# A change to a kernel

A Trainium2 kernel in raw Bass. Each change is traced through the code before it is run; then its result is given, and at the end why.

## The kernel

This version passes the check below. Parts that the changes do not touch are left out, as marked.

~~~python
import concourse.bass as bass
from concourse import mybir
from contextlib import ExitStack, contextmanager
F32 = mybir.dt.float32
BF16 = mybir.dt.bfloat16
I32 = mybir.dt.int32
ALU = mybir.AluOpType
ACT = mybir.ActivationFunctionType
AX = mybir.AxisListType
P = 128
B, L, D = 8, 512, 128
T = L // P
NT = B * T
H, HD = 16, 8
# ... lines 15 to 19 left out
HH = H // 2
VW = 32
class Chain:
    def __init__(self, eng, sem, base=0):
        self.eng, self.sem, self.base, self.n = eng, sem, base, 0
    def add(self, ins):
        ins.then_inc(self.sem, 1)
# ... lines 27 to 32 stand in the diff
            return own.enter_context(nc.sbuf_tensor(name, shape, dt))
        def ps(name, shape, dt=F32):
            return own.enter_context(nc.psum_tensor(name, shape, dt))
        def sem(name):
            return nc.alloc_semaphore(name)
        E = A["gW"].shape[1]
# ... lines 39 to 41 left out
        xn_t = sb("xn_t", [P, 2, T, D], F32)
# ... lines 43 to 49 stand in the diff
        wqk = sb("wqk", [P, 2, D], F32)
# ... lines 51 to 61 left out
        x_in = [sem(f"x_in{u}") for u in range(2)]
# ... lines 63 to 69 stand in the diff
        vg_kept = sem("vg_kept")
        qk_out = [sem(f"qk_out{u}") for u in range(2)]
        x_d = A["x"].rearrange("b (t p) d -> b p t d", p=P)
        block = own.enter_context(nc.Block())
        @block.sync
        def _(sp):
# ... lines 76 to 89 left out
            def store_qk(i, u):
                b = i * 2 + u
                sp.wait_ge(part3, b + 1)
                for n, dst in ((0, R["q_dram"]), (1, R["k_dram"])):
                    sp.dma_start(dst[bass.ds(b, 1)].rearrange("o c p t -> (o p) c t"), qk_p[:, u, n]).then_inc(qk_out[u], 16)
            load_x(0, 0, True)
            load_x(0, 1, True)
            with sp.Fori(1, B // 2) as i:
# ... lines 98 to 111 stand in the diff
            nc.gpsimd.affine_select(out=ident[:], in_=ident[:], compare_op=ALU.not_equal, fill=1.0, base=0,
                                    pattern=[[-1, P]], channel_multiplier=1).then_inc(ident_set, 1)
            for n, stacks in enumerate((R["qs"], R["ks"])):
                nc.gpsimd.memset(stacks[:].bitcast(F32), 0.0).then_inc(stacks_zero, 1)
# ... lines 116 to 126 left out
                    nc.gpsimd.tensor_tensor(R["acc"][:, rows, :], x_t[:, u], xn_t[:, u], ALU.add).then_inc(kept, 1)
                    nc.gpsimd.tensor_copy(R["xn"][:, rows, :], xn_t[:, u]).then_inc(kept, 1)
                    pool.wait_ge(T_kept, b + 1)
                    nc.gpsimd.tensor_copy(R["xnT"][:, bass.ds(b * L, L)], xT_t[:, u]).then_inc(kept, 1)
# ... lines 131 to 205 left out
                        last = nc.tensor.transpose(p_T[:, t * P:(t + 1) * P], xn_t[:, u, t], R["ident"][:])
# ... lines 207 to 217 left out
def attention(nc, ctx, A, R):
    with ExitStack() as own:
        def sb(name, shape, dt):
            return own.enter_context(nc.sbuf_tensor(name, shape, dt))
        def ps(name, shape, dt=F32):
            return own.enter_context(nc.psum_tensor(name, shape, dt))
        def sem(name):
            return nc.alloc_semaphore(name)
# ... lines 226 to 231 left out
        at = sb("at", [P, 2, H, T, HD], F32)
# ... lines 233 to 249 left out
        b_dve_r = sem("b_dve_r")
# ... lines 251 to 257 stand in the diff
        LOADS = 2 * len(ROW_RUNS) * 16
        q_v = R["q_dram"].rearrange("b c (p h) t -> b c p (h t)", p=HD)
        k_v = R["k_dram"].rearrange("b c (p h) t -> b c p (h t)", p=HD)
        block = own.enter_context(nc.Block())
        @block.sync
        def _(sp):
# ... lines 264 to 283 left out
            for u in range(2):
# ... lines 285 to 290 stand in the diff
                sp.wait_ge(at_done, b * 4 + 4)
# ... lines 292 to 295 left out
            def batch(b, u, first=False, maxima=True, stacks=True):
                for hf in range(2):
                    if stacks:
                        sp.wait_ge(pv_done, b * UNITS + (hf + 1) * (UNITS // 2))
                        stack(b + 2, u, hf)
                    if maxima:
                        place_max(b + 1, 1 - u, hf, b * 2 + 3 + hf)
                reshape_out(b, u, first)
            for u in range(2):
                batch(u, u, first=True)
            with sp.Fori(1, B // 2 - 1) as i:
                for u in range(2):
# ... lines 308 to 313 stand in the diff
            nc.gpsimd.tensor_copy(R["identb"][:], R["ident"][:]).then_inc(identb_set, 1)
# ... lines 315 to 320 left out
            def batch(b, u, more):
                rows = bass.ds(b * T, T)
                pool.wait_ge(at_in, b * 16 + 16)
                nc.gpsimd.tensor_tensor(R["acc"][:, rows, :], R["acc"][:, rows, :], att[:, u], ALU.add).then_inc(added, 1)
                if more:
                    place_v(b + 2, u)
# ... lines 327 to 337 stand in the diff
                h, t = n // T, n % T
# ... lines 339 to 379 left out
                    last = nc.tensor.transpose(p_m[:, t * P:(t + 1) * P], os_t[:, t::T], R["ident"][:])
# ... lines 381 to 425 left out
        def _(act):
            def batch(b, first):
                for w in range(UNITS):
                    for x in range(2):
                        act.wait_ge(st_done, b * (2 * UNITS) + 2 * w + x + 1)
                        if x == 0 and not (first and w < 2):
                            act.wait_ge(pv_done, b * UNITS + w - 1)
                        nc.scalar.activation(pr[:, w % 2, 2 * x:2 * x + 2], p_st[:, x], ACT.Exp).then_inc(exp_done, 1)
            batch(0, True)
            with act.Fori(1, B) as b:
                batch(b, False)
# ... lines 437 to 519 left out
def route(nc, ctx, R, tag, w, E, K, TILES):
    gate, slot, chosen, owner = R[tag + "gate"], R[tag + "slot"], R[tag + "chosen"], R[tag + "owner"]
    with ExitStack() as own:
        def sb(name, shape, dt=F32):
            return own.enter_context(nc.sbuf_tensor(tag + name, shape, dt))
        def sem(name):
            return nc.alloc_semaphore(tag + name)
        e_no = sb("e_no", [P, NT, E])
        t_rows = sb("t_rows", [P, E, NT])
        tile_no = sb("tile_no", [P, TILES, E])
# ... lines 530 to 535 left out
        pick = sb("pick", [P, K, NT, E])
# ... lines 537 to 541 left out
        tiles = sb("tiles", [P, E])
        cum = sb("cum", [P, E])
        base = sb("base", [P, E])
# ... lines 545 to 551 stand in the diff
        tables, chain, picked_set, counted = sem("tables"), sem("chain"), sem("picked_set"), sem("counted")
        block = own.enter_context(nc.Block())
# ... lines 554 to 566 left out
        def _(pe):
            pe.wait_ge(tables, 7)
            pe.wait_ge(picked_set, 1)
            nc.tensor.matmul(p_rank[:], below[:], picked[:], start=True, stop=True)
            nc.tensor.matmul(p_total[:], ones[:], picked[:], start=True, stop=True).then_inc(counted, 1)
        @block.vector
        def _(dve):
            steps = Chain(dve, chain)
            def step(ins):
                steps.add(ins)
                steps.settle()
# ... lines 578 to 604 left out
            step(stt(out=place[:], in0=base[:].unsqueeze(2).to_broadcast([P, E, NT]), scalar=float(P), in1=place[:],
                     op0=ALU.mult, op1=ALU.add))
            for k in range(K):
# ... lines 608 to 615 stand in the diff
        def sem(name):
            return nc.alloc_semaphore(name)
        top = own.enter_context(nc.sbuf_tensor("r_top", [P, 3, NT], F32))
        logits, weights = R["logits"], R["weights"]
        chain, shifted, expd = sem("r_chain"), sem("r_shifted"), sem("r_expd")
        block = own.enter_context(nc.Block())
# ... lines 622 to 624 left out
        def _(dve):
# ... lines 626 to 633 left out
            steps.settle()
            nc.vector.tensor_tensor(weights[:], weights[:], by_row(top[:, 2]), ALU.mult)
        @block.scalar
# ... lines 637 to 705 stand in the diff
    C1 = N1 // P
    CF = W2.shape[1] // E
    owner = R[tag + "owner"]
    GROUPS = TILES // GROUP
    with ExitStack() as own:
        def sb(name, shape, dt=F32):
            return own.enter_context(nc.sbuf_tensor(tag + name, shape, dt))
        def sem(name):
            return nc.alloc_semaphore(tag + name)
        xs = sb("xs", [P, 3, GROUP, D])
        xT = sb("xT", [P, 2, GROUP * P])
        w1 = sb("w1t", [P, GROUP, N1])
        w2 = sb("w2t", [P, 3, GROUP, CF, D])
# ... lines 719 to 727 left out
        x_turned, x_kept, w1_kept, w2_kept, h_done, sil_done, hid_done, y_done, y_kept = (
            sem(n) for n in ("x_turned", "x_kept", "w1_kept", "w2_kept", "h_done", "sil_done", "hid_done", "y_done", "y_kept"))
        t_in = table_in.rearrange("(j p) d -> p j d", p=P)
        t_out = table_out.rearrange("(j p) d -> p j d", p=P)
        block = own.enter_context(nc.Block())
        def all_groups(eng, group, lo=0, hi=GROUPS):
# ... lines 734 to 767 left out
                    last = nc.tensor.transpose(p_x[:, n * P:(n + 1) * P], xs[:, u % 3, n], R["ident"][:])
# ... lines 769 to 865 left out
def expert_biases(nc, ctx, A, R, E):
    CF, CS = A["rb1"].shape[1] // P, A["sb1"].shape[1] // P
    with ExitStack() as own:
        rows = own.enter_context(nc.sbuf_tensor("b_rows", [E * CF + CS, P], F32))
        p_b = own.enter_context(nc.psum_tensor("p_b", [P, E * CF + CS], F32))
        b_in, b_turned, w_in = (nc.alloc_semaphore(n) for n in ("b_in", "b_turned", "sw_in"))
        g_set = nc.alloc_semaphore("g_set")
        block = own.enter_context(nc.Block())
        @block.sync
        def _(sp):
            sp.dma_start(rows[0:E * CF], A["rb1"].rearrange("e (c p) -> (e c) p", p=P)).then_inc(b_in, 16)
            sp.dma_start(rows[E * CF:], A["sb1"].rearrange("o (c p) -> (o c) p", p=P)).then_inc(b_in, 16)
            sp.dma_start(R["b2"][0:E], A["rb2"]).then_inc(w_in, 16)
            sp.dma_start(R["b2"][E:E + 1], A["sb2"]).then_inc(w_in, 16)
            sp.dma_start(R["sw1"][:], A["sW1"].rearrange("o p f -> (o p) f")).then_inc(w_in, 16)
            sp.dma_start(R["sw2"][:], A["sW2"].rearrange("o (c p) d -> (o p) c d", p=P)).then_inc(w_in, 16)
            sp.wait_ge(w_in, 64)
        @block.tensor
        def _(pe):
            pe.wait_ge(b_in, 32)
            n = E * CF + CS
            nc.tensor.transpose(p_b[:], rows[:], R["ident"][0:n, 0:n]).then_inc(b_turned, 1)
        @block.vector
        def _(dve):
            nc.vector.memset(R["gates"][:, :, E], 1.0).then_inc(g_set, 1)
# ... lines 891 to 897 stand in the diff
        def sb(name, shape, dt=F32):
            return own.enter_context(nc.sbuf_tensor("s_" + name, shape, dt))
        def sem(name):
            return nc.alloc_semaphore("s_" + name)
# ... lines 902 to 906 left out
# ... lines 907 to 913 stand in the diff
# ... lines 914 to 920 left out
                    last = nc.tensor.transpose(p_g[:, t * P:(t + 1) * P], gs[:, t], R["ident"][:])
# ... lines 922 to 941 left out
        def _(act):
            def batch(b, u, first):
                for c in range(CS):
                    act.wait_ge(h_done, b * CS + c + 1)
                    if c == 0 and not first:
                        act.wait_ge(o_done, b - 1)
                    nc.scalar.activation(hs[:, u, c], p_h[:, c], ACT.Gelu, bias=R["b1T"][:, S0 + c:S0 + c + 1]).then_inc(hs_done, 1)
            for u in range(2):
                batch(u, u, True)
            with act.Fori(1, B // 2) as i:
                for u in range(2):
                    batch(i * 2 + u, u, False)
# ... lines 954 to 996 left out
NS = 16
DR = 128
def norm_and_mix(nc, ctx, A, R):
    E = A["w_router"].shape[0]
    with ExitStack() as own:
        def sb(name, shape, dt=F32):
            return own.enter_context(nc.sbuf_tensor("m_" + name, shape, dt))
        def sem(name):
            return nc.alloc_semaphore("m_" + name)
# ... lines 1006 to 1012 left out
        minus_half = sb("minus_half", [P, T])
        xc = sb("xc", [P, T, D])
        sq = sb("sq", [P, T, D])
        stat = sb("stat", [P, 2, 4, T])
        xs = sb("xs", [P, 2, T, D])
        xn_t = sb("xn_t", [P, 2, T, D])
        hn = sb("hn", [P, T, D])
# ... lines 1020 to 1025 stand in the diff
        w_in, r_turned, r_kept, wtap_set, set_up = sem("w_in"), sem("r_turned"), sem("r_kept"), sem("wtap_set"), sem("set_up")
        x_kept, chain, var_done, rstd_done, xn_done, hn_done, h_ready, added = (
            sem("x_kept"), sem("chain"), sem("var_done"), sem("rstd_done"), sem("xn_done"), sem("hn_done"), sem("h_ready"), sem("added"))
        x_turned, xT_kept, h_turned, hT_kept, g_done, g_kept, c_done, c_kept, copied = (
            sem("x_turned"), sem("xT_kept"), sem("h_turned"), sem("hT_kept"), sem("g_done"), sem("g_kept"), sem("c_done"), sem("c_kept"), sem("copied"))
        block = own.enter_context(nc.Block())
        LOADS = 16 * (6 + NC)
        @block.sync
        def _(sp):
# ... lines 1035 to 1042 left out
            sp.wait_ge(w_in, LOADS)
        @block.gpsimd
        def _(pool):
# ... lines 1046 to 1064 stand in the diff
            for k in range(TAPS):
# ... lines 1066 to 1072 stand in the diff
                def rstd(n):
# ... lines 1074 to 1081 stand in the diff
                dve.wait_ge(hn_done, b + 1)
                steps.add(nc.vector.tensor_tensor(hn[:], hn[:], nw[:, 0].unsqueeze(1).to_broadcast([P, T, D]), ALU.mult))
                steps.settle()
                nc.vector.tensor_tensor(h_t[:, u], hn[:], nw[:, 1].unsqueeze(1).to_broadcast([P, T, D]), ALU.add).then_inc(h_ready, 1)
                dve.wait_ge(g_done, b + 1)
                nc.vector.tensor_copy(R["logits2"][:, bass.ds(b * T, T), :], p_g[:]).then_inc(g_kept, 1)
# ... lines 1088 to 1096 left out
            nc.tensor.transpose(p_g[:].rearrange("p t e -> p (t e)")[:, 0:E], rrows[:], R["ident"][0:E, 0:E]).then_inc(r_turned, 1)
# ... lines 1098 to 1105 left out
                    last = nc.tensor.transpose(p_T[:, 0, t * P:(t + 1) * P], xn_t[:, u, t], R["ident"][:])
# ... lines 1107 to 1111 left out
                    last = nc.tensor.transpose(p_T[:, 1, t * P:(t + 1) * P], h_t[:, u, t], R["ident"][:])
# ... lines 1113 to 1159 left out
def step_sizes(nc, ctx, A, R):
    with ExitStack() as own:
        def sb(name, shape, dt=F32):
            return own.enter_context(nc.sbuf_tensor("d_" + name, shape, dt))
        def sem(name):
            return nc.alloc_semaphore("d_" + name)
        BC = 2 * NS
# ... lines 1167 to 1171 left out
        first = sb("first", [3 * BC, L], BF16)
# ... lines 1173 to 1175 left out
        z_pos = sb("z_pos", [P, NC, L])
        z_ln = sb("z_ln", [P, NC, L])
        p_dr = own.enter_context(nc.psum_tensor("d_p_dr", [P, L], F32))
        p_bc = own.enter_context(nc.psum_tensor("d_p_bc", [3 * BC, L], F32))
        p_z = own.enter_context(nc.psum_tensor("d_p_z", [P, NC, L], F32))
# ... lines 1181 to 1186 stand in the diff
        def _(sp):
            sp.dma_start(xpw[:], A["x_proj_w"].rearrange("(c p) n -> p c n", p=P)).then_inc(w_in, 16)
            sp.dma_start(dtw[:], A["dt_proj_w"]).then_inc(w_in, 16)
            for c in range(NC):
                sp.dma_start(dtb[:, c:c + 1], A["dt_proj_b"][c * P:(c + 1) * P].unsqueeze(1)).then_inc(w_in, 16)
        @block.gpsimd
# ... lines 1193 to 1201 stand in the diff
            pe.wait_ge(bcw_set, 1)
            def batch(b, is_first):
                tok = bass.ds(b * L, L)
# ... lines 1205 to 1222 left out
            with pe.Fori(1, B) as b:
# ... lines 1224 to 1229 stand in the diff
                act.wait_ge(z_done, b + 1)
                if not is_first:
                    act.wait_ge(d_done, b)
# ... lines 1233 to 1246 left out
        def _(dve):
            dve.wait_ge(a_exp, 1)
            nc.vector.tensor_scalar(R["A_neg"][:], R["A_neg"][:], -1.0, None, ALU.mult)
            def batch(b, is_first):
# ... lines 1251 to 1260 left out
                dve.wait_ge(split, b * 4 + 2)
                nc.vector.tensor_copy(first[BC:2 * BC], rest[BC:2 * BC])
                nc.vector.tensor_copy(first[2 * BC:], rest[2 * BC:]).then_inc(split, 1)
# ... lines 1264 to 1272 stand in the diff
            return own.enter_context(nc.sbuf_tensor("y_" + name, shape, dt))
# ... lines 1274 to 1280 stand in the diff
        du = sb("du", [P, 2, NC, L])
# ... lines 1282 to 1287 left out
        p_b = own.enter_context(nc.psum_tensor("y_p_b", [P, 2, L], F32))
# ... lines 1289 to 1296 stand in the diff
        LOADS = 16 * (1 + NC)
        def on_pool(n, c):
            return (n, c) != (NS - 1, 1)
# ... lines 1300 to 1308 left out
        def _(sp):
            sp.dma_start(opw[:], A["out_proj_w"].rearrange("(c p) d -> p c d", p=P)).then_inc(w_in, 16)
            for c in range(NC):
# ... lines 1312 to 1323 stand in the diff
                    pool.wait_ge(b_kept, b * NS + n + 1)
                    for c in range(NC):
                        if on_pool(n, c):
                            if not (first and n < 2):
                                pool.wait_ge(h_done, b * NS * NC + (n - 2) * NC + c + 1)
                            nc.gpsimd.tensor_tensor(dbu[:, n % 2, c], du[:, u, c], bs[:, n % 2], ALU.mult).then_inc(dbu_done, 1)
            batch(0, 0, True)
            batch(1, 1, False)
            with pool.Fori(1, B // 2) as i:
                for u in range(2):
                    batch(i * 2 + u, u, False)
# ... lines 1335 to 1341 stand in the diff
                    if n == 1:
                        pe.wait_ge(dbu_dve, b * N_DVE)
                nc.tensor.matmul(p_b[:, n % 2], pick[:, n], R["bc"][:, bass.ds(b * L, L)], start=True, stop=True).then_inc(b_done, 1)
# ... lines 1345 to 1353 left out
                    nc.tensor.matmul(p_y[:, c], R["ident"][:], hc[:, n % 2, c], start=n == 0, stop=n == NS - 1).then_inc(y_sum, 1)
# ... lines 1355 to 1388 left out
            def step(b, u):
                nc.scalar.activation(dl[:, u], R["delta"][:, :, bass.ds(b * L, L)], ACT.Copy).then_inc(dl_done, 1)
# ... lines 1391 to 1416 left out
        def _(dve):
# ... lines 1418 to 1422 left out
                nc.vector.tensor_tensor(du[:, u], R["delta"][:, :, tok], R["u"][:, :, tok], ALU.mult).then_inc(du_done, 1)
# ... lines 1424 to 1479 left out
            batch(B - 1, 1, False, after=False)
# ... lines 1481 to 1498 stand in the diff
    with ExitStack() as own:
        def sb(name, shape, dt=F32):
# ... lines 1501 to 1506 stand in the diff
        hid = sb("hid", [P, 2, CF, L])
        p_w = own.enter_context(nc.psum_tensor("v_p_w", [P, 2, CF, P], F32))
        p_h = own.enter_context(nc.psum_tensor("v_p_h", [P, 2, CF, L], F32))
# ... lines 1510 to 1521 stand in the diff
# ... lines 1522 to 1525 left out
                    last = nc.tensor.transpose(p_w[:, 0, c], raw[:, m, c], R["ident"][:])
# ... lines 1527 to 1534 left out
                        last = nc.tensor.matmul(p_h[:, m, c], wT[:, m, c], R["xnT"][:, tok], start=True, stop=True)
# ... lines 1536 to 1548 left out
            with pe.Fori(1, B // 2) as i:
                for u in range(2):
                    hidden(i * 2 + u, False)
# ... lines 1552 to 1557 stand in the diff
                    act.wait_ge(hid_done, b)
                nc.scalar.activation(sil[:], p_h[:, 0], ACT.Silu).then_inc(sil_done, 1)
            batch(0, True)
            with act.Fori(1, B) as b:
# ... lines 1562 to 1567 stand in the diff
            def batch(b, u, first):
                dve.wait_ge(up_done, b + 1)
                dve.wait_ge(sil_done, b + 1)
                if not first:
                    dve.wait_ge(o_done, b - 1)
                nc.vector.tensor_tensor(hid[:, u], sil[:], p_h[:, 1], ALU.mult).then_inc(hid_done, 1)
                dve.wait_ge(o_done, b + 1)
                rows = R["acc"][:, bass.ds(b * T, T), :]
                nc.vector.tensor_tensor(rows, rows, p_o[:, u], ALU.add).then_inc(o_added, 1)
            for u in range(2):
                batch(u, u, True)
# ... lines 1579 to 1599 stand in the diff
        block = own.enter_context(nc.Block())
        @block.sync
        def _(sp):
            sp.dma_start(out.rearrange("b (t p) d -> p (b t) d", p=P), R["acc"][:]).then_inc(stored, 16)
            sp.wait_ge(stored, 16)
@contextmanager
def signals_of_a_part(nc):
    before = nc.snapshot_sems()
# ... lines 1608 to 1610 left out
def two_layers(nc, A, out):
    E0, K0, E1 = A["gW"].shape[1], 3, A["w_router"].shape[0]
    tiles0, tiles1 = whole(most_tiles(K0 * B * L, E0)), whole(most_tiles(B * L, E1))
    CF0, CS = A["rb1"].shape[1] // P, A["sb1"].shape[1] // P
    def dram(name, shape, dt=F32):
        return nc.dram_tensor(name, shape, dt).ap()
    with ExitStack() as ctx:
        R = {}
        def keep(scope, name, shape, dt=F32, tag="sb"):
            R[name] = scope.enter_context(nc.sbuf_tensor(name + "_" + tag, shape, dt))
# ... lines 1621 to 1623 left out
        for tag, E, K, tiles in (("a", E0, K0, tiles0), ("b", E1, 1, tiles1)):
            keep(ctx, tag + "gate", [P, K, NT])
            keep(ctx, tag + "slot", [P, K, NT], I32)
            keep(ctx, tag + "chosen", [P, NT, E])
            keep(ctx, tag + "owner", [P, tiles], I32)
            R[tag + "table"] = dram(tag + "_table", [tiles * P, D])
# ... lines 1630 to 1684 stand in the diff
_INS = {
# ... lines 1686 to 1711 left out
~~~

## The check

Each version is built for the chip and then run in the instruction-level simulator with its race detector on. The run must end, and the outputs must be finite and agree with the reference within bounds. A version can fail by a data race, a semaphore race, a deadlock, NaN or inf, wrong values, a read of memory that it has not written, or a refusal by the build. The simulator fills memory that was never written with NaN and refuses most reads of bytes that still belong to an earlier tile.

## Change 1, to the kernel above

~~~diff
--- before.py
+++ after.py
@@ -27,6 +27,19 @@
         self.n += 1
     def settle(self):
         self.eng.wait_ge(self.sem, self.base + self.n)
+def scatter_rows(nc, R, tag, slot, tiles, sent):
+    for t in tiles:
+        for k in range(slot.shape[1]):
+            nc.gpsimd.indirect_dma_start(
+                out=R[tag + "table"], out_offset=bass.IndirectOffsetOnAxis(ap=slot[:, k, t:t + 1], axis=0),
+                in_=R["xn"][:, t], in_offset=None).then_inc(sent, 16)
+def gather_rows(nc, R, tag, slot, b, got, arrived):
+    K = slot.shape[1]
+    for t in range(T):
+        for k in range(K):
+            nc.gpsimd.indirect_dma_start(
+                out=got[:, t * K + k], out_offset=None, in_=R[tag + "answers"],
+                in_offset=bass.IndirectOffsetOnAxis(ap=slot[:, k, b * T + t:b * T + t + 1], axis=0)).then_inc(arrived, 16)
 def norm_and_project(nc, ctx, A, R):
     with ExitStack() as own:
         def sb(name, shape, dt):
@@ -43,7 +56,8 @@
         xT_t = sb("xT_t", [P, 2, L], F32)
         stat = sb("stat", [P, 2, 4, T], F32)
         minus_half = sb("minus_half", [P, T], F32)
-        qk_f = sb("qk_f", [P, 2, 2, L], F32)
+        zeros = sb("zeros", [P, D], F32)
+        qk_f = R["aw1"][:].rearrange("p e f -> p (e f)")[:, 0:4 * L].rearrange("p (u n t) -> p u n t", u=2, n=2)
         qk_r = sb("qk_r", [P, 2, 2, L], F32)
         qk_p = sb("qk_p", [P, 2, 2, 3, L], BF16)
         wqkv = sb("wqkv", [P, 3 * D], F32)
@@ -63,7 +77,7 @@
         xc_done, sq_done, xn_done, a_dve = sem("xc_done"), sem("sq_done"), sem("xn_done"), sem("a_dve")
         T_done, T_kept, q_done, k_done, vg_done = sem("T_done"), sem("T_kept"), sem("q_done"), sem("k_done"), sem("vg_done")
         part1, rest1, part2, part3 = sem("part1"), sem("rest1"), sem("part2"), sem("part3")
-        stacks_zero = sem("stacks_zero")
+        stacks_zero, zeros_set = sem("stacks_zero"), sem("zeros_set")
         half_set, w_turned = sem("half_set"), sem("w_turned")
         a_act, rstd_done = sem("a_act"), sem("rstd_done")
         kept = sem("kept")
@@ -98,14 +112,21 @@
                 for u in range(2):
                     load_x(i, u, False)
                     store_qk(i - 1, u)
+            sp.wait_ge(zeros_set, 1)
+            for table in (R["atable"], R["btable"]):
+                n = table.shape[0] // P
+                sp.dma_start(table.rearrange("(p a) d -> p a d", p=P),
+                             zeros[:].unsqueeze(1).to_broadcast([P, n, D])).then_inc(R["cleared"], 16)
             for u in range(2):
                 store_qk(B // 2 - 1, u)
             for u in range(2):
                 sp.wait_ge(qk_out[u], 32 * (B // 2))
+            sp.wait_ge(R["cleared"], 32)
         @block.gpsimd
         def _(pool):
             ident = R["ident"]
             nc.gpsimd.memset(minus_half[:], -0.5).then_inc(half_set, 1)
+            nc.gpsimd.memset(zeros[:], 0.0).then_inc(zeros_set, 1)
             pool.wait_ge(half_set, 1)
             nc.gpsimd.memset(ident[:], 0.0).then_inc(ident_set, 1)
             pool.wait_ge(ident_set, 1)
@@ -251,7 +272,7 @@
         b_dve, parts_done, nmT_done, nmT_kept, nm_out = (
             sem("b_dve"), sem("parts_done"), sem("nmT_done"), sem("nmT_kept"), sem("nm_out"))
         nm_in = [sem(f"nm_in{h}") for h in range(2)]
-        identb_set = sem("identb_set")
+        identb_set, scattered, loaded = sem("identb_set"), sem("scattered"), sem("aloaded")
         UNITS = 4 * T
         SCORES = H * T
         ROW_RUNS = [(0, 3), (3, 5), (5, 6)]
@@ -285,6 +306,7 @@
                 sp.dma_start(ks[SR:MR, u], ones[:].unsqueeze(1).to_broadcast([3, H, L])).then_inc(ones_in, 16)
             for h in range(2):
                 place_max(0, 0, h, 1 + h)
+            load_first(sp, R, "a", A["rW1"], loaded)
             def reshape_out(b, u, first):
                 if not first:
                     sp.wait_ge(added, b - 1)
@@ -308,6 +330,7 @@
                     batch(i * 2 + u, u)
             batch(B - 2, 0, stacks=False)
             batch(B - 1, 1, maxima=False, stacks=False)
+            sp.wait_ge(loaded, 16)
         @block.gpsimd
         def _(pool):
             nc.gpsimd.memset(ones[:], 1.0).then_inc(ones_set, 1)
@@ -327,11 +350,17 @@
             pool.wait_ge(va_zero, 2)
             place_v(0, 0)
             place_v(1, 1)
-            with pool.Fori(0, B // 2 - 1) as i:
+            cuts = [0, NT // 2, 3 * NT // 4, NT]
+            scatter_rows(nc, R, "a", R["aslot"], range(cuts[0], cuts[1]), scattered)
+            for u in range(2):
+                batch(u, u, True)
+                scatter_rows(nc, R, "a", R["aslot"], range(cuts[u + 1], cuts[u + 2]), scattered)
+            with pool.Fori(1, B // 2 - 1) as i:
                 for u in range(2):
                     batch(i * 2 + u, u, True)
             for u in range(2):
                 batch(B - 2 + u, u, False)
+            pool.wait_ge(scattered, 16 * R["aslot"].shape[1] * NT)
         @block.tensor
         def _(pe):
             def max_scores(b, u, n, first=False):
@@ -545,7 +574,6 @@
         place = sb("place", [P, E, NT])
         prod = sb("prod", [P, NT, E])
         slot_f = sb("slot_f", [P, K, NT])
-        passed = sb("passed", [P, TILES, E])
         owner_f = sb("owner_f", [P, TILES])
         p_rank = own.enter_context(nc.psum_tensor(tag + "p_rank", [P, E, NT], F32))
         p_total = own.enter_context(nc.psum_tensor(tag + "p_total", [P, E, NT], F32))
@@ -608,8 +636,8 @@
                 step(tt(prod[:], pick[:, k], place[:].rearrange("p e t -> p t e"), ALU.mult))
                 step(nc.vector.tensor_reduce(slot_f[:, k], prod[:], AX.X, ALU.add))
             step(nc.vector.tensor_copy(slot[:], slot_f[:]))
-            step(tt(passed[:], tile_no[:], cum[:].unsqueeze(1).to_broadcast([P, TILES, E]), ALU.is_ge))
-            step(nc.vector.tensor_reduce(owner_f[:], passed[:], AX.X, ALU.add))
+            step(tt(tile_no[:], tile_no[:], cum[:].unsqueeze(1).to_broadcast([P, TILES, E]), ALU.is_ge))
+            step(nc.vector.tensor_reduce(owner_f[:], tile_no[:], AX.X, ALU.add))
             step(nc.vector.tensor_scalar(owner[:], owner_f[:], float(E - 1), None, ALU.min))
 def softmax_weights(nc, ctx, R, E):
     with ExitStack() as own:
@@ -637,69 +665,20 @@
         def _(act):
             act.wait_ge(shifted, 1)
             nc.scalar.activation(weights[:], weights[:], ACT.Exp).then_inc(expd, 1)
-def scatter_rows(nc, ctx, tag, slot, rows, K, table):
-    with ExitStack() as own:
-        sent = nc.alloc_semaphore(tag + "sent")
-        block = own.enter_context(nc.Block())
-        @block.gpsimd
-        def _(pool):
-            for t in range(NT):
-                for k in range(K):
-                    nc.gpsimd.indirect_dma_start(
-                        out=table, out_offset=bass.IndirectOffsetOnAxis(ap=slot[:, k, t:t + 1], axis=0),
-                        in_=rows[:, t], in_offset=None).then_inc(sent, 16)
-            pool.wait_ge(sent, 16 * K * NT)
-def gather_rows(nc, ctx, R, tag, slot, K, table):
-    gate = R[tag + "gate"] if K > 1 else None
-    DEPTH = 4
-    with ExitStack() as own:
-        got = own.enter_context(nc.sbuf_tensor(tag + "got", [P, DEPTH, K, D], F32))
-        arrived = [nc.alloc_semaphore(tag + f"arrived{n}") for n in range(DEPTH)]
-        taken = nc.alloc_semaphore(tag + "taken")
-        block = own.enter_context(nc.Block())
-        @block.gpsimd
-        def _(pool):
-            for t in range(NT):
-                if t >= DEPTH:
-                    pool.wait_ge(taken, K * (t - DEPTH + 1))
-                for k in range(K):
-                    nc.gpsimd.indirect_dma_start(
-                        out=got[:, t % DEPTH, k], out_offset=None, in_=table,
-                        in_offset=bass.IndirectOffsetOnAxis(ap=slot[:, k, t:t + 1], axis=0)).then_inc(arrived[t % DEPTH], 16)
-        @block.vector
-        def _(dve):
-            for t in range(NT):
-                dve.wait_ge(arrived[t % DEPTH], 16 * K * (t // DEPTH + 1))
-                for k in range(K):
-                    acc, row = R["acc"][:, t], got[:, t % DEPTH, k]
-                    if k:
-                        dve.wait_ge(taken, K * t + k)
-                    if gate is None:
-                        ins = nc.vector.tensor_tensor(acc, acc, row, ALU.add)
-                    else:
-                        ins = nc.vector.scalar_tensor_tensor(out=acc, in0=row, scalar=gate[:, k, t:t + 1], in1=acc,
-                                                             op0=ALU.mult, op1=ALU.add)
-                    ins.then_inc(taken, 1)
 GROUP = 4
 def whole(tiles):
     return -(-tiles // GROUP) * GROUP
 PER_LOAD = 4
-def load_experts(sp, R, tag, w1_d, w2_d, loaded):
+def load_first(sp, R, tag, w1_d, loaded):
     sp.dma_start(R[tag + "w1"][:], w1_d.rearrange("e p f -> p e f")).then_inc(loaded, 16)
+def load_second(sp, R, tag, w2_d, loaded):
     E, C = w2_d.shape[0], w2_d.shape[1] // P
-    for lo in range(0, E, PER_LOAD):
+    starts = range(0, E, PER_LOAD)
+    for lo in starts:
         hi = min(lo + PER_LOAD, E)
         sp.dma_start(R[tag + "w2"][:, lo * C:hi * C],
                      w2_d[lo:hi].rearrange("e (c p) d -> p (e c) d", p=P)).then_inc(loaded, 16)
-def expert_loads(E):
-    return 16 + 16 * len(range(0, E, PER_LOAD))
-def load_phase(nc, R, tag, w1, w2):
-    loaded = nc.alloc_semaphore(tag + "loaded")
-    with nc.Block() as block:
-        @block.sync
-        def _(sp):
-            load_experts(sp, R, tag, w1, w2, loaded)
-            sp.wait_ge(loaded, expert_loads(w1.shape[0]))
+    return len(starts)
 def expert_tiles(nc, R, tag, TILES, E, table_in, table_out, gated):
     W1, W2 = R[tag + "w1"], R[tag + "w2"]
     N1 = W1.shape[2]
@@ -891,7 +870,7 @@
             nc.vector.tensor_tensor(R["gates"][:, :, 0:E], R["achosen"][:], R["weights"][:], ALU.mult).then_inc(g_set, 1)
             dve.wait_ge(b_turned, 1)
             nc.vector.tensor_copy(R["b1T"][:], p_b[:])
-def shared_expert(nc, ctx, R, E):
+def shared_expert(nc, ctx, A, R, E):
     CS = R["sw2"].shape[1]
     S0 = R["b1T"].shape[1] - CS
     with ExitStack() as own:
@@ -907,7 +886,12 @@
         p_o = own.enter_context(nc.psum_tensor("s_p_o", [P, 2, T, D], F32))
         h_done, hs_done, gs_done, g_turned, g_kept, o_done, o_added = (
             sem(n) for n in ("h_done", "hs_done", "gs_done", "g_turned", "g_kept", "o_done", "o_added"))
+        loaded = sem("loaded")
         block = own.enter_context(nc.Block())
+        @block.sync
+        def _(sp):
+            loads = load_second(sp, R, "a", A["rW2"], loaded)
+            sp.wait_ge(loaded, 16 * loads)
         @block.tensor
         def _(pe):
             def hidden(b, first):
@@ -1020,6 +1004,9 @@
         h_t = sb("h_t", [P, 2, T, D])
         xT_t = sb("xT_t", [P, 2, L])
         hT_t = sb("hT_t", [P, 2, TAPS - 1 + L])
+        K = R["aslot"].shape[1]
+        got = R["bw1"][:].rearrange("p e f -> p (e f)")[:, 0:2 * T * K * D].rearrange("p (u r d) -> p u r d", u=2, d=D)
+        arrived, taken = [sem(f"arrived{u}") for u in range(2)], sem("taken")
         p_T = own.enter_context(nc.psum_tensor("m_p_T", [P, 2, L], F32))
         p_g = own.enter_context(nc.psum_tensor("m_p_g", [P, T, E], F32))
         p_c = own.enter_context(nc.psum_tensor("m_p_c", [P, 4, L], F32))
@@ -1046,19 +1033,22 @@
             nc.gpsimd.memset(minus_half[:], -0.5).then_inc(set_up, 1)
             nc.gpsimd.memset(hT_t[:, :, 0:TAPS - 1], 0.0).then_inc(set_up, 1)
             pool.wait_ge(set_up, 2)
-            with pool.Fori(0, B // 2) as i:
-                for u in range(2):
-                    b = i * 2 + u
-                    rows = bass.ds(b * T, T)
-                    pool.wait_ge(var_done, b * 2 + 1)
-                    nc.gpsimd.tensor_tensor(stat[:, 0, 3], stat[:, 0, 1], minus_half[:], ALU.pow).then_inc(rstd_done, 1)
-                    pool.wait_ge(xn_done, b + 1)
-                    nc.gpsimd.tensor_copy(R["xn"][:, rows, :], xn_t[:, u]).then_inc(copied, 1)
-                    pool.wait_ge(var_done, b * 2 + 2)
-                    nc.gpsimd.tensor_tensor(stat[:, 1, 3], stat[:, 1, 1], minus_half[:], ALU.pow).then_inc(rstd_done, 1)
-                    nc.gpsimd.tensor_tensor(R["acc"][:, rows, :], xs[:, u], xn_t[:, u], ALU.add).then_inc(copied, 1)
-                    pool.wait_ge(xT_kept, b + 1)
-                    nc.gpsimd.tensor_copy(R["xnT"][:, bass.ds(b * L, L)], xT_t[:, u]).then_inc(copied, 1)
+            for b in range(2):
+                gather_rows(nc, R, "a", R["aslot"], b, got[:, b], arrived[b])
+            for b in range(B):
+                u, rows = b % 2, slice(b * T, (b + 1) * T)
+                pool.wait_ge(var_done, b * 2 + 1)
+                nc.gpsimd.tensor_tensor(stat[:, 0, 3], stat[:, 0, 1], minus_half[:], ALU.pow).then_inc(rstd_done, 1)
+                pool.wait_ge(xn_done, b + 1)
+                nc.gpsimd.tensor_copy(R["xn"][:, rows, :], xn_t[:, u]).then_inc(copied, 1)
+                pool.wait_ge(var_done, b * 2 + 2)
+                nc.gpsimd.tensor_tensor(stat[:, 1, 3], stat[:, 1, 1], minus_half[:], ALU.pow).then_inc(rstd_done, 1)
+                nc.gpsimd.tensor_tensor(R["acc"][:, rows, :], xs[:, u], xn_t[:, u], ALU.add).then_inc(copied, 1)
+                pool.wait_ge(xT_kept, b + 1)
+                nc.gpsimd.tensor_copy(R["xnT"][:, b * L:(b + 1) * L], xT_t[:, u]).then_inc(copied, 1)
+                if b + 2 < B:
+                    pool.wait_ge(taken, b + 1)
+                    gather_rows(nc, R, "a", R["aslot"], b + 2, got[:, u], arrived[u])
         @block.vector
         def _(dve):
             dve.wait_ge(w_in, LOADS)
@@ -1066,7 +1056,7 @@
                 nc.vector.tensor_tensor(wtap[:, k], inw[:, 0:DI], taps[:, :, k], ALU.mult).then_inc(wtap_set, 1)
             dve.wait_ge(r_turned, 1)
             nc.vector.tensor_copy(rT[:], p_g[:].rearrange("p t e -> p (t e)")[:, 0:E]).then_inc(r_kept, 1)
-            STEPS = 12
+            STEPS = 11 + (K - 1) * T
             def batch(i, u, first):
                 b = i * 2 + u
                 steps = Chain(dve, chain, b * STEPS)
@@ -1074,8 +1064,18 @@
                     return lambda: dve.wait_ge(rstd_done, b * 2 + n)
                 if not first:
                     dve.wait_ge(copied, b * 3 - 3)
-                steps.add(nc.vector.tensor_copy(xs[:, u], R["acc"][:, bass.ds(b * T, T), :]))
-                steps.settle()
+                dve.wait_ge(arrived[u], i * (16 * K * T) + 16 * K * T)
+                for k in range(K):
+                    if k:
+                        steps.settle()
+                    for t in range(T):
+                        last = nc.vector.scalar_tensor_tensor(
+                            out=xs[:, u, t], in0=got[:, u, t * K + k], scalar=R["agate"][:, k, bass.ds(b * T + t, 1)],
+                            in1=R["acc"][:, bass.ds(b * T + t, 1), :] if k == 0 else xs[:, u, t], op0=ALU.mult, op1=ALU.add)
+                        if k < K - 1:
+                            steps.add(last)
+                last.then_inc(taken, 1)
+                dve.wait_ge(taken, b + 1)
                 norm_chain(nc, dve, var_done, steps, xs[:, u], xc[:], sq[:], stat[:, 0], xn_t[:, u], xn_done, rstd(1))
                 dve.wait_ge(xn_done, b + 1)
                 norm_chain(nc, dve, var_done, steps, xn_t[:, u], xc[:], sq[:], stat[:, 1], hn[:], hn_done, rstd(2))
@@ -1181,6 +1181,8 @@
         w_in, bcw_set, a_exp, dr_done, dr_kept, bc_done, z_done, z_read, z_chain, ln_done, d_done = (
             sem(n) for n in ("w_in", "bcw_set", "a_exp", "dr_done", "dr_kept", "bc_done", "z_done", "z_read", "z_chain", "ln_done", "d_done"))
         split = sem("split")
+        got = sb("got", [P, 2, T, D])
+        arrived, taken = [sem(f"arrived{u}") for u in range(2)], sem("taken")
         block = own.enter_context(nc.Block())
         LOADS = 16 * (2 + NC)
         @block.sync
@@ -1193,9 +1195,14 @@
         def _(pool):
             pool.wait_ge(w_in, LOADS)
             nc.gpsimd.tensor_copy(bcw[:], xpw[:, :, DR:].unsqueeze(2).to_broadcast([P, NC, 3, BC])).then_inc(bcw_set, 1)
-            with pool.Fori(0, B) as b:
+            for b in range(2):
+                gather_rows(nc, R, "b", R["bslot"], b, got[:, b], arrived[b])
+            for b in range(B):
                 pool.wait_ge(ln_done, b + 1)
-                nc.gpsimd.tensor_tensor(R["delta"][:, :, bass.ds(b * L, L)], z_pos[:], z_ln[:], ALU.add).then_inc(d_done, 1)
+                nc.gpsimd.tensor_tensor(R["delta"][:, :, b * L:(b + 1) * L], z_pos[:], z_ln[:], ALU.add).then_inc(d_done, 1)
+                if b + 2 < B:
+                    pool.wait_ge(taken, b + 1)
+                    gather_rows(nc, R, "b", R["bslot"], b + 2, got[:, b % 2], arrived[b % 2])
         @block.tensor
         def _(pe):
             pe.wait_ge(w_in, LOADS)
@@ -1224,6 +1231,9 @@
                 batch(b, False)
         @block.scalar
         def _(act):
+            for r in range(3):
+                part = slice(r * BC, (r + 1) * BC)
+                nc.scalar.activation(R["pick"][part], R["ident"][part, part].unsqueeze(2).to_broadcast([BC, BC, P]), ACT.Copy)
             act.wait_ge(w_in, LOADS)
             nc.scalar.activation(R["A_neg"][:], R["A_log"][:], ACT.Exp).then_inc(a_exp, 1)
             def batch(b, is_first):
@@ -1264,9 +1274,18 @@
                 dve.wait_ge(split, b * 4 + 3)
                 nc.vector.tensor_copy(R["bc"][BC:2 * BC, tok], first[BC:2 * BC])
                 nc.vector.tensor_tensor(R["bc"][2 * BC:, tok], rest[2 * BC:], first[2 * BC:], ALU.subtract).then_inc(split, 1)
+            def add_experts(i, u):
+                dve.wait_ge(arrived[u], i * (16 * T) + 16 * T)
+                rows = R["acc"][:, bass.ds((i * 2 + u) * T, T), :]
+                nc.vector.tensor_tensor(rows, rows, got[:, u], ALU.add).then_inc(taken, 1)
             batch(0, True)
-            with dve.Fori(1, B) as b:
-                batch(b, False)
+            add_experts(0, 0)
+            batch(1, False)
+            add_experts(0, 1)
+            with dve.Fori(1, B // 2) as i:
+                for u in range(2):
+                    batch(i * 2 + u, False)
+                    add_experts(i, u)
 def state_space(nc, ctx, A, R):
     with ExitStack() as own:
         def sb(name, shape, dt=F32):
@@ -1274,7 +1293,7 @@
         def sem(name):
             return nc.alloc_semaphore("y_" + name)
         BC = 2 * NS
-        pick = sb("pick", [3 * BC, BC, P], BF16)
+        pick = R["pick"]
         opw = sb("opw", [P, NC, D])
         dpar = sb("dpar", [P, NC])
         dl = sb("dl", [P, 2, NC, L])
@@ -1289,8 +1308,8 @@
         p_c = own.enter_context(nc.psum_tensor("y_p_c", [P, 2, L], F32))
         p_y = own.enter_context(nc.psum_tensor("y_p_y", [P, NC, L], F32))
         p_o = own.enter_context(nc.psum_tensor("y_p_o", [P, T, D], F32))
-        (w_in, pick_set, du_done, b_done, c_done, b_kept, da_done, dbu_done, dbu_dve, h_done, hc_done, y_sum, yu, yz_done, o_done, o_added) = (
-            sem(n) for n in ("w_in", "pick_set", "du_done", "b_done", "c_done", "b_kept", "da_done", "dbu_done", "dbu_dve", "h_done",
+        (w_in, du_done, b_done, c_done, b_kept, da_done, dbu_done, dbu_dve, h_done, hc_done, y_sum, yu, yz_done, o_done, o_added) = (
+            sem(n) for n in ("w_in", "du_done", "b_done", "c_done", "b_kept", "da_done", "dbu_done", "dbu_dve", "h_done",
                              "hc_done", "y_sum", "yu", "yz_done", "o_done", "o_added"))
         dl_done = sem("dl_done")
         block = own.enter_context(nc.Block())
@@ -1312,12 +1331,6 @@
                 sp.dma_start(dpar[:, c:c + 1], A["D_param"][c * P:(c + 1) * P].unsqueeze(1)).then_inc(w_in, 16)
         @block.gpsimd
         def _(pool):
-            nc.gpsimd.memset(pick[:], 1.0).then_inc(pick_set, 1)
-            for r in range(3):
-                pool.wait_ge(pick_set, r + 1)
-                part = pick[r * BC:(r + 1) * BC]
-                nc.gpsimd.affine_select(out=part, in_=part, compare_op=ALU.is_equal, fill=0.0, base=0,
-                                        pattern=[[-1, BC], [0, P]], channel_multiplier=1).then_inc(pick_set, 1)
             def batch(b, u, first):
                 pool.wait_ge(du_done, b + 1)
                 for n in range(NS):
@@ -1335,7 +1348,6 @@
         @block.tensor
         def _(pe):
             pe.wait_ge(w_in, LOADS)
-            pe.wait_ge(pick_set, 4)
             def spread_b(b, n, first):
                 if not (first and n < 2):
                     pe.wait_ge(b_kept, b * NS + n - 1)
@@ -1481,18 +1493,6 @@
             times_c(B - 1, NS - 1, False)
             gate(B - 1, 1)
             add_out(B - 1)
-def scale_rows(nc, ctx, R):
-    with ExitStack() as own:
-        score = own.enter_context(nc.sbuf_tensor("z_score", [P, NT], F32))
-        scored = nc.alloc_semaphore("z_scored")
-        block = own.enter_context(nc.Block())
-        @block.scalar
-        def _(act):
-            nc.scalar.activation(score[:], R["bgate"][:, 0], ACT.Sigmoid).then_inc(scored, 1)
-        @block.vector
-        def _(dve):
-            dve.wait_ge(scored, 1)
-            nc.vector.tensor_tensor(R["xn"][:], R["xn"][:], score[:].unsqueeze(2).to_broadcast([P, NT, D]), ALU.mult)
 def shared_gated(nc, ctx, A, R):
     F = A["w_gate"].shape[0]
     CF = F // P
@@ -1501,6 +1501,7 @@
             return own.enter_context(nc.sbuf_tensor("v_" + name, shape, dt))
         def sem(name):
             return nc.alloc_semaphore("v_" + name)
+        score = sb("score", [P, NT])
         raw = sb("raw", [P, 3, CF, P])
         wT = sb("wT", [P, 3, CF, P])
         sil = sb("sil", [P, CF, L])
@@ -1510,12 +1511,21 @@
         p_o = own.enter_context(nc.psum_tensor("v_p_o", [P, 2, T, D], F32))
         w_in, w_turned, w_kept, gate_done, up_done, sil_done, hid_done, o_done, o_added = (
             sem(n) for n in ("w_in", "w_turned", "w_kept", "gate_done", "up_done", "sil_done", "hid_done", "o_done", "o_added"))
+        scored, scaled, scattered, loaded = sem("scored"), sem("scaled"), sem("scattered"), sem("bloaded")
         block = own.enter_context(nc.Block())
+        @block.gpsimd
+        def _(pool):
+            pool.wait_ge(scaled, 1)
+            scatter_rows(nc, R, "b", R["bslot"], range(NT), scattered)
+            pool.wait_ge(scattered, 16 * NT)
         @block.sync
         def _(sp):
             sp.dma_start(raw[:, 0], A["w_gate"].rearrange("(c p) d -> p c d", p=P)).then_inc(w_in, 16)
             sp.dma_start(raw[:, 1], A["w_up"].rearrange("(c p) d -> p c d", p=P)).then_inc(w_in, 16)
             sp.dma_start(raw[:, 2], A["w_down"].rearrange("d (c p) -> d c p", p=P)).then_inc(w_in, 16)
+            load_first(sp, R, "b", A["gate_up"], loaded)
+            loads = 1 + load_second(sp, R, "b", A["down"], loaded)
+            sp.wait_ge(loaded, 16 * loads)
         @block.tensor
         def _(pe):
             pe.wait_ge(w_in, 48)
@@ -1552,6 +1562,7 @@
                     output(i * 2 + u, u, False)
         @block.scalar
         def _(act):
+            nc.scalar.activation(score[:], R["bgate"][:, 0], ACT.Sigmoid).then_inc(scored, 1)
             def batch(b, first):
                 act.wait_ge(gate_done, b + 1)
                 if not first:
@@ -1562,6 +1573,9 @@
                 batch(b, False)
         @block.vector
         def _(dve):
+            dve.wait_ge(scored, 1)
+            nc.vector.tensor_tensor(R["xn"][:], R["xn"][:], score[:].unsqueeze(2).to_broadcast([P, NT, D]),
+                                    ALU.mult).then_inc(scaled, 1)
             for m in range(3):
                 dve.wait_ge(w_turned, m + 1)
                 nc.vector.tensor_copy(wT[:, m], p_w[:, 0]).then_inc(w_kept, 1)
@@ -1579,21 +1593,6 @@
             with dve.Fori(1, B // 2) as i:
                 for u in range(2):
                     batch(i * 2 + u, u, False)
-def clear_tables(nc, ctx, R):
-    with ExitStack() as own:
-        zeros = own.enter_context(nc.sbuf_tensor("t_zeros", [P, D], F32))
-        zeros_set, cleared = (nc.alloc_semaphore("t_" + n) for n in ("zeros_set", "cleared"))
-        block = own.enter_context(nc.Block())
-        @block.vector
-        def _(dve):
-            nc.vector.memset(zeros[:], 0.0).then_inc(zeros_set, 1)
-        @block.sync
-        def _(sp):
-            sp.wait_ge(zeros_set, 1)
-            for table in (R["atable"], R["btable"]):
-                n = table.shape[0] // P
-                sp.dma_start(table.rearrange("(p a) d -> p a d", p=P), zeros[:].unsqueeze(1).to_broadcast([P, n, D])).then_inc(cleared, 16)
-            sp.wait_ge(cleared, 32)
 def store_acc(nc, ctx, R, out):
     with ExitStack() as own:
         stored = nc.alloc_semaphore("stored")
@@ -1630,55 +1629,49 @@
             R[tag + "answers"] = dram(tag + "_answers", [tiles * P, D])
         R["q_dram"], R["k_dram"] = dram("q_parts", [B, 3, P, L], BF16), dram("k_parts", [B, 3, P, L], BF16)
         R["at_dram"], R["nm_dram"] = dram("heads_out", [2, L * D]), dram("max_rows", [2, 3 * HH, L], BF16)
-        clear_tables(nc, ctx, R)
+        R["cleared"] = nc.alloc_semaphore("cleared")
         with ExitStack() as first, signals_of_a_part(nc):
             keep(first, "xn", [P, NT, D])
             keep(first, "xnT", [P, B * L])
             keep(first, "logits", [P, NT, E0])
             keep(first, "weights", [P, NT, E0])
+            keep(first, "aw1", [P, E0, CF0 * P])
             with ExitStack() as heads:
                 keep(heads, "v", [P, NT, D])
                 keep(heads, "qs", [P, 2, H, L], BF16)
                 keep(heads, "ks", [P, 2, H, L], BF16)
                 norm_and_project(nc, ctx, A, R)
+                softmax_weights(nc, ctx, R, E0)
+                route(nc, ctx, R, "a", R["weights"][:], E0, K0, tiles0)
                 attention(nc, ctx, A, R)
+            keep(first, "aw2", [P, E0 * CF0, D])
             keep(first, "gates", [P, NT, E0 + 1])
             keep(first, "b1T", [P, E0 * CF0 + CS])
             keep(first, "b2", [E0 + 1, D])
             keep(first, "sw1", [P, CS * P])
             keep(first, "sw2", [P, CS, D])
-            keep(first, "aw1", [P, E0, CF0 * P])
-            keep(first, "aw2", [P, E0 * CF0, D])
-            softmax_weights(nc, ctx, R, E0)
-            route(nc, ctx, R, "a", R["weights"][:], E0, K0, tiles0)
-            scatter_rows(nc, ctx, "a", R["aslot"], R["xn"], K0, R["atable"])
             expert_biases(nc, ctx, A, R, E0)
-            shared_expert(nc, ctx, R, E0)
-            load_phase(nc, R, "a", A["rW1"], A["rW2"])
+            shared_expert(nc, ctx, A, R, E0)
             expert_tiles(nc, R, "a", tiles0, E0, R["atable"], R["aanswers"], False)
-            gather_rows(nc, ctx, R, "a", R["aslot"], K0, R["aanswers"])
         with ExitStack() as states:
             keep(states, "u", [P, NC, B * L])
             keep(states, "g", [P, NC, B * L])
             keep(states, "A_log", [P, NC, NS])
             keep(states, "A_neg", [P, NC, NS])
-            with ExitStack() as rows:
-                keep(rows, "xn", [P, NT, D], tag="second")
-                keep(rows, "xnT", [P, B * L], tag="second")
-                keep(rows, "logits2", [P, NT, E1])
-                norm_and_mix(nc, ctx, A, R)
-                route(nc, ctx, R, "b", R["logits2"][:], E1, 1, tiles1)
-                scale_rows(nc, ctx, R)
-                scatter_rows(nc, ctx, "b", R["bslot"], R["xn"], 1, R["btable"])
-                shared_gated(nc, ctx, A, R)
             with ExitStack() as experts:
                 keep(experts, "bw1", [P, E1, A["gate_up"].shape[2]])
                 keep(experts, "bw2", [P, E1 * A["down"].shape[1] // P, D])
-                load_phase(nc, R, "b", A["gate_up"], A["down"])
+                with ExitStack() as rows:
+                    keep(rows, "xn", [P, NT, D], tag="second")
+                    keep(rows, "xnT", [P, B * L], tag="second")
+                    keep(rows, "logits2", [P, NT, E1])
+                    norm_and_mix(nc, ctx, A, R)
+                    route(nc, ctx, R, "b", R["logits2"][:], E1, 1, tiles1)
+                    shared_gated(nc, ctx, A, R)
                 expert_tiles(nc, R, "b", tiles1, E1, R["btable"], R["banswers"], True)
-            gather_rows(nc, ctx, R, "b", R["bslot"], 1, R["banswers"])
             keep(states, "delta", [P, NC, B * L])
             keep(states, "bc", [3 * 2 * NS, B * L], BF16)
+            keep(states, "pick", [3 * 2 * NS, 2 * NS, P], BF16)
             step_sizes(nc, ctx, A, R)
             state_space(nc, ctx, A, R)
         store_acc(nc, ctx, R, out)
~~~

### Trace

1. Hunks in order.
 - Helpers: `scatter_rows` and `gather_rows` become plain issue loops; `load_experts` splits into `load_first` and `load_second`.
 - `norm_and_project`: `qk_f` becomes a view of `R["aw1"]`; `zeros`, `zeros_set` and `R["cleared"]` take over the table clearing.
 - `attention`: scatter on Pool, `aw1` load on SP, Pool loop partly peeled.
 - `route`: `passed` goes, `tile_no` is overwritten.
 - `shared_expert`: loads `aw2`.
 - `norm_and_mix`: gathers into a view of `bw1`, weighted sum on DVE, `STEPS` changed.
 - `step_sizes`: gather of "b" rows, `add_experts`, `pick` built on ACT.
 - `state_space`: `pick_set` removed.
 - `shared_gated`: scaling, scatter, loads of `bw1`/`bw2`.
 - `two_layers`: new order and scopes.

2. Table clearing. Pool writes `zeros` and increments `zeros_set`; SP waits for 1, issues two stores at 16 each, and ends with `sp.wait_ge(R["cleared"], 32)`. Both tables are complete before the block ends, hence before either scatter. The name is allocated before the first scope and used in one block only.

3. `qk_f` over `aw1`. The view takes 4·512 = 2048 floats out of E0·CF0·128. E0 and CF0 come from left-out inputs, so whether 2048 fit cannot be computed. In time the two uses are separate: `qk_f` belongs to `norm_and_project`, `load_first` is issued in `attention`, a later block, and SP closes it with `sp.wait_ge(loaded, 16)`.

4. Moved `softmax_weights` and `route`. They read `logits` and `weights`, both kept in `first`; `logits` is presumably filled in left-out lines of `norm_and_project`, which still runs earlier. In-place `tile_no`: same element, same access pattern, float32 in and out, and `step` settles before the reduce reads it. No printed later reader exists.

5. Attention's Pool queue. Slots come from `route`, rows from `xn`, both finished. Tiles 0–15, 16–23, 24–31 make 32; with K = 3 that is 96 DMAs, and 96·16 = 1536 equals `16 * R["aslot"].shape[1] * NT`. Only the final total is awaited, so partial counts mislead nobody. The old loop covered b = 0..5; now b = 0, 1, then i = 1, 2 gives 2..5, then 6, 7. Each b is done once. Could the 48 leading scatters hang SP? SP waits on `added, b - 1`, and Pool needs no SP event before issuing them; this is a delay only. Nothing printed in attention writes `xn`.

6. `aw2`: kept after `heads` is released, loaded in `shared_expert`, awaited at 16 per chunk with `len(starts)` returned. `expert_tiles` follows in a later block.

7. `norm_and_mix` counts. Per batch T·K = 12 gathers, 192 on `arrived[u]`. DVE waits for i·192 + 192: b=0 gives 192, b=2 gives 384, b=6 gives 768, and four batches per u do total 768. Might a later gather fill an earlier count? Pool issues batch b+2 only after `pool.wait_ge(taken, b + 1)`, and `taken` for b rises after DVE passed its own `arrived` wait. Every earlier increment is already in.

8. The DVE chain there. k = 0 and k = 1 each add four increments: settles at 4 and 8. k = 2 adds none except `taken` on t = 3. So 8 replace the old single copy: 12 − 1 + 8 = 19 = 11 + (3−1)·4. The three unsignalled k = 2 instructions precede a signalled one on a queue that the Trainium skill's PSUM page calls strict FIFO for VectorE; but that orders issue, so is completion implied? Its VectorE page says the next op does not start until the pipe empties, apart from ops not held, and adds that this alone gives no visibility without a semaphore. Here a semaphore is on the last op, with ops of the same start partition and length; one intervening op is also measured to remove staleness. The same shape stands in the passing `first[BC:2 * BC]` pair, closed by the second copy's `split`.

9. Overwrites in that block. `xs[:, u]` is last read by Pool's acc add of b−2; `dve.wait_ge(copied, b * 3 - 3)` covers all three increments of every batch through b−2. `acc` rows of b are read by DVE before `var_done` b·2+2, which Pool awaits before writing them. `got[:, u]` is refilled after `taken`. The view needs 2·12·128 = 3072 floats of `bw1`; E1's inputs are left out.

10. Operand form: `in1` is `R["acc"][:, bass.ds(b * T + t, 1), :]`, [P,1,128], against `out` [P,128]. Element counts agree at 128 per partition, and the unit dimension adds no address step. The engine's pattern is legal; whether the builder compares ranks is not shown. The scalar is [P,1], float32. All inputs start at partition 0.

11. Deadlock there? Pool issues batches 0 and 1 without waiting; DVE b needs `arrived` and Pool's `rstd_done`; Pool's `taken` wait comes after events that DVE has passed. At b = 6, 7 the `if` skips it.

12. `step_sizes`. Four gathers, 64 per batch; waits 64, 128, 192, 256 per u. Pool b gives `d_done` before waiting `taken` b+1, so ACT's wait for that `d_done` is not behind it. DVE batches: 0, 1, then 2..7, each followed by `add_experts`. `acc` has no other printed accessor in this block.

13. `pick`. For r = 0, 1, 2, ident[part, part] is a 32×32 identity, broadcast over 128: exactly the old p == j mask, at partitions 0, 32, 64. ACT writes 4096 bf16 per partition in SBUF, under the 64K limit. PE reads it one block later, so dropping `pick_set` loses no order; Pool's `batch` keeps its own `du_done` wait.

14. `shared_gated`. ACT `scored` → DVE scales `xn` → `scaled` → Pool scatter, awaited at 16·32 = 512 before `xn` is released. The hidden matmuls read `xnT`, not `xn`. `bw1` is no longer the gather buffer by then. Loads are 1 + chunks, all awaited.

15. Space: `aw1` is now live in attention and `bw1`, `bw2` in `norm_and_mix`. The totals need left-out tiles and cannot be formed.

16. Weighing. No race, count mismatch or unwritten read follows from printed lines. The riskiest new access is the gather into the `bw1` view, closed by `pool.wait_ge(taken, b + 1)` and the per-slot `arrived` waits. What remains is a possible builder refusal over space, view size or the [P,1,D] operand. A pass is expected.

Verdict before the run: it passes the check (chance of passing: 75 in 100).

### Result

The version passed the check.

## Why change 1 passed

A near version failed with a data race:

~~~text
RaceCondition: Serialization hazard (Pool instruction with Q7 core 2 reading SBUF partitions 32-47 then Pool instruction with Q7 core 0 reading SBUF partitions 32-47): the earlier instruction completes at semaphore $171 >= 128 and engine Pool has only waited for $171 >= 64 when the current instruction issues; two Q7 cores both reading, or both writing, the same 16 SBUF partitions at the same time can corrupt data and hang the Pool engine (seen on trn2 hardware). Make the Pool engine wait for the earlier instruction's completion before it issues the current one.
Earlier instruction:
[cut]
~~~

From that version to this one:

~~~diff
--- before.py
+++ after.py
@@ -1181,5 +1181,5 @@
         w_in, bcw_set, a_exp, dr_done, dr_kept, bc_done, z_done, z_read, z_chain, ln_done, d_done = (
             sem(n) for n in ("w_in", "bcw_set", "a_exp", "dr_done", "dr_kept", "bc_done", "z_done", "z_read", "z_chain", "ln_done", "d_done"))
-        split, pick_set = sem("split"), sem("pick_set")
+        split = sem("split")
         got = sb("got", [P, 2, T, D])
         arrived, taken = [sem(f"arrived{u}") for u in range(2)], sem("taken")
@@ -1198,6 +1198,4 @@
             for b in range(2):
                 gather_rows(nc, R, "b", R["bslot"], b, got[:, b], arrived[b])
-            pick = R["pick"]
-            nc.gpsimd.memset(pick[:], 1.0).then_inc(pick_set, 1)
             for b in range(B):
                 pool.wait_ge(ln_done, b + 1)
@@ -1206,10 +1204,4 @@
                     pool.wait_ge(taken, b + 1)
                     gather_rows(nc, R, "b", R["bslot"], b + 2, got[:, b % 2], arrived[b % 2])
-                if b < 3:
-                    pool.wait_ge(pick_set, b + 1)
-                    pool.wait_ge(d_done, b + 1)
-                    part = pick[b * BC:(b + 1) * BC]
-                    nc.gpsimd.affine_select(out=part, in_=part, compare_op=ALU.is_equal, fill=0.0, base=0,
-                                            pattern=[[-1, BC], [0, P]], channel_multiplier=1).then_inc(pick_set, 1)
         @block.tensor
         def _(pe):
@@ -1240,4 +1232,7 @@
         @block.scalar
         def _(act):
+            for r in range(3):
+                part = slice(r * BC, (r + 1) * BC)
+                nc.scalar.activation(R["pick"][part], R["ident"][part, part].unsqueeze(2).to_broadcast([BC, BC, P]), ACT.Copy)
             act.wait_ge(w_in, LOADS)
             nc.scalar.activation(R["A_neg"][:], R["A_log"][:], ACT.Exp).then_inc(a_exp, 1)
~~~

The place most easily broken is `step_sizes`, where Pool now has `gather_rows` in flight beside its compute. The near version also built `pick` there, calling `nc.gpsimd.affine_select` on `pick[b * BC:(b + 1) * BC]`. With BC = 32, the b = 1 slice starts at partition 32, so core 0 serves partitions 32-47. An instruction starting at partition 0 gives those partitions to core 2.

The message cuts off the earlier instruction. It is likely a gather issued for b + 2: each batch adds 64 to `arrived`, so a slot's second gather batch completes at 128. Pool's `taken` wait proves only that the first batch, at 64, arrived. The waits on `pick_set` and `d_done` cover neither second batch.

The deciding rule comes from the message: two Q7 cores must not both read, or both write, the same 16 partitions at once. Here `nc.scalar.activation(R["pick"][part], ...)` puts the mask on ScalarE. The compute left to Pool in this block, `bcw`, and `delta`, starts at partition 0, so its cores keep the gathers' map. In the passing kernel the same masks stood in `state_space`, a block whose printed Pool code issued no gathers.

On a chip. No chip run of this version is shown, and a pass in the simulator leaves that open.

The trace in hindsight. Step 13 decided it: the mask equals the old one, is written by ACT, and is read a block later. Steps 7 and 12 recount correctly (192 per gather batch on `arrived[u]` and 64), as does step 8's 19. The trace never asked which Q7 cores touch which partitions while gathers are outstanding, so the risk shown by the near run closed unseen. The pass settles the doubts over the `aw1` and `bw1` view sizes in steps 3 and 9, the operand rank in step 10 and the space in step 15. Step 4's writer of `logits` was a guess resting on left-out lines.

To carry over. When gathers on the Pool queue are moved beside Pool compute, compare the start partitions of the operands and find the wait that covers each gather's full count before an instruction with a shifted start. A wait for an earlier batch on the same semaphore does not cover the later one.
